# A change to a kernel

A Trainium2 kernel in raw Bass. Each change is traced through the code before it is run; then its result is given, and at the end why.

## The inputs

The reference program's inputs, by name, type and shape:

~~~text
L0_attn_x: float32 [16, 512, 128]
L0_attn_W_q: float32 [128, 128]
L0_attn_b_q: float32 [128]
L0_attn_W_k: float32 [128, 128]
L0_attn_b_k: float32 [128]
L0_attn_W_v: float32 [128, 128]
L0_attn_b_v: float32 [128]
L0_attn_W_o: float32 [128, 128]
L0_attn_b_o: float32 [128]
L0_attn_rel_k_table: float32 [5, 8]
L0_attn_rel_v_table: float32 [5, 8]
L0_ffn_router_w: float32 [8, 128]
L0_ffn_router_bias: float32 [8]
L0_ffn_sw1: float32 [128, 256]
L0_ffn_sw3: float32 [128, 256]
L0_ffn_sw2: float32 [256, 128]
L0_ffn_ew1: float32 [8, 128, 128]
L0_ffn_ew2: float32 [8, 128, 128]
~~~

## The kernel

This version passes the check below. Parts that the changes do not touch are left out, as marked.

~~~python
from contextlib import ExitStack
import numpy as np
import concourse.bass as bass
from concourse import mybir
F32 = mybir.dt.float32
F16 = mybir.dt.float16
BF16 = mybir.dt.bfloat16
U32 = mybir.dt.uint32
F32R = mybir.dt.float32r
ALU = mybir.AluOpType
ACT = mybir.ActivationFunctionType
AX = mybir.AxisListType
P = 128
NSEQ, SEQ = 16, 512
NT = SEQ // P
H, D = 16, 8
NPAIR, NGRP = H // 2, H // 4
SCALE = float(D) ** -0.5
EPS = 1e-5
M_UNIT = 16.0
MASKED = -1e30
HALF = P // 2
M_ROW = HALF - 1
# ... lines 24 to 32 stand in the diff
HALF_UNITS = NUNIT // 2
PROB_AT = {(pr, kt): (u, at) for u, parts in enumerate(E_UNITS) for pr, kt, at in parts}
AT = {"e_sums": 1, "av2": 2, "v1": 3, "v0": 5, "m1": 5, "av3": 6, "xT": 6, "s_tok": 7, "oT": 8, "q": 9,
      "av0": 10, "oproj": 10, "k": 10, "m0": 15, "av1": 17, "xn2": 18, "logits": 19}
STAGE = {"av2": "C", "e_sums": "A", "m1": "B", "s_tok": "A", "av3": "C", "v0": "A", "v1": "A", "oT": "C", "xT": "F",
# ... lines 38 to 40 left out
def ring_order(uses, units):
    return [what for _, what in sorted([(2 * AT[w] - 0.5, w) for w in uses] + [(i, f"{units}{i}") for i in range(NUNIT)])]
# ... lines 43 to 47 left out
CHAIN_DVE, CHAIN_POOL = 38, 14
class Step:
    def __init__(self, t0, u=None):
        self.t0, self.u = t0, u
        self.F, self.A, self.B, self.C = self._on(t0).values()
        self.f, self.a, self.b, self.c = t0, t0 - 1, t0 - 2, t0 - 3
    @staticmethod
    def _on(t):
        return {stage: 0 <= t - lag < NSEQ for lag, stage in enumerate("FABC")}
    def seq(self, s0):
        return s0 if self.u is None else self.u * 2 + s0
    def at(self, count, rate):
        return count if self.u is None else self.u * (2 * rate) + count
    def _uses(self, order, what):
        before = sum(self._on(t)[STAGE[w]] for t in range(self.t0) for w in order)
        return before + sum(self._on(self.t0)[STAGE[w]] for w in order[:order.index(what)])
# ... lines 64 to 76 left out
        return self.at(sum(self._on(t)[STAGE[w]] for t in range(self.t0) for w in E_RING), len(E_RING))
# ... lines 78 to 99 left out
EARLY = NSEQ - 2
# ... lines 101 to 108 left out
class Own:
    def __init__(self, eng, sem, per_step):
        self.eng, self.sem, self.per_step, self.n, self.base = eng, sem, per_step, 0, None
    def begin(self, st):
        if st.t0 == LOOP0:
            self.loop0 = self.n
        if st.t0 == LOOP0 + LOOP_STEPS:
            self.n = self.loop0 + self.per_step * LOOP_STEPS
        self.st = st
# ... lines 118 to 121 left out
    def begin_ffn(self, f):
        if f.s0 == 2 and f.u is not None:
# ... lines 124 to 126 left out
        self.st, self.first = Step(0, f.u), self.n
    def end(self):
        if LOOP0 <= self.st.t0 < NSEQ and self.per_step != self.n - self.first:
            raise AssertionError((self.n - self.first, self.per_step))
    def mark(self, ins):
        ins.then_inc(self.sem, 1)
        self.n += 1
    def settle(self, apart=None):
        self.eng.wait_ge(self.sem, self.st.at(self.n, self.per_step))
        if apart is not None:
            self.eng.sem_inc(apart, 1)
# ... lines 138 to 143 left out
def block_kernel(nc, x, W_q, b_q, W_k, b_k, W_v, b_v, W_o, b_o, rel_k, rel_v,
                 router_w, router_bias, sw1, sw3, sw2, ew1, ew2, out):
    ctx = ExitStack()
    with ctx:
        def sb(name, shape, dt=F32):
            return ctx.enter_context(nc.sbuf_tensor(name, shape, dt))
        def sem(name):
# ... lines 151 to 160 stand in the diff
        wk_in = sb("wk_in", [P, P])
        wq = sb("wq", [P, P])
        wk = sb("wk", [P, P])
        wv = sb("wv", [P, P])
# ... lines 165 to 186 left out
        gates_dram = nc.dram_tensor("gates_dram", [NSEQ * NE * NT, P], F32, kind="Internal").ap()
# ... lines 188 to 192 left out
        with ExitStack() as fronts:
            def sb_front(name, shape, dt=F32):
                return fronts.enter_context(nc.sbuf_tensor(name, shape, dt))
# ... lines 196 to 203 left out
            kl = sb_front("kl", [P, SEQ], F16)
            e0 = sb_front("e0", [P, SEQ])
            e1 = sb_front("e1", [P, SEQ])
        gate_rows = sb("gate_rows", [P, NE, SEQ])
# ... lines 208 to 214 stand in the diff
        p01 = sb("p01", [P, 2, NT, H])
        mT = [sb(f"mT{i}", [H // 2, SEQ], F16) for i in range(2)]
        v_near = sb("v_near", [P, 2, NT, P])
        pv_near = v_near
        vp = [sb(f"vp{i}", [P, NT, H, 32]) for i in range(2)]
        near = [sb(f"near{i}", [P, NT, P]) for i in range(2)]
        p_near = [sb(f"p_near{i}", [P, NT, H]) for i in range(2)]
# ... lines 222 to 242 left out
        one = [sb(f"one{i}", [P, NSEQ * NT, NE]) for i in range(2)]
# ... lines 244 to 248 left out
        with ExitStack() as attention:
            def sb_attention(name, shape, dt=F32):
                return attention.enter_context(nc.sbuf_tensor(name, shape, dt))
            qs0 = sb_attention("qs0", [P, NPAIR, SEQ], F16)
            ks0 = sb_attention("ks0", [P, NPAIR, SEQ], F16)
            sb_attention("apart", [P, NPAIR, SEQ], F16)
# ... lines 255 to 257 left out
            qs, ks = [qs0, qs1], [ks0, ks1]
# ... lines 259 to 275 left out
        ps_e = [ctx.enter_context(nc.psum_tensor(f"ps_e{i}", [P, SEQ], F32)) for i in range(RING)]
        ps_s = [ctx.enter_context(nc.psum_tensor(f"ps_s{i}", [P, SEQ], F32)) for i in range(RING)]
        ps_av = ctx.enter_context(nc.psum_tensor("ps_av", [P, SEQ], F32))
# ... lines 279 to 285 stand in the diff
            v_ready near_ready m16_ready mrow0 mrow1 d_ready p_ready
            p_masked av_full av_copied o_ready
            stats2 x1_ready stats3 xn2_ready xnT_stored
# ... lines 289 to 291 left out
        S = {n: sem(n) for n in names}
        x_loaded = [S["x_loaded0"], S["x_loaded1"], S["x_loaded2"]]
        stacks = [[S[f"stacks{par}{half}"] for half in range(2)] for par in range(2)]
        mrow = [S["mrow0"], S["mrow1"]]
        s_free = [S[f"s_free{i}"] for i in range(RING)]
        gate_in = [sem(f"gate_in{i}") for i in range(NE)]
        front = [ps_e[0], ps_e[1], ps_e[2], ps_s[0]]
# ... lines 299 to 305 stand in the diff
            return v.rearrange("(hf p4 b d) -> b hf d p4", hf=2, b=2, d=D)
        passed = {n: S["passed_" + n] for n in ("sp", "pool", "dve", "pe")}
        block = ctx.enter_context(nc.Block())
        @block.sync
        def _(sp):
            def load(dst, src):
                sp.dma_start(dst, src, allow_slow_non_contiguous=True).then_inc(S["qk_loaded"], 16)
            sp.dma_start(xr[:, 0, :].rearrange("p (i d) -> p i d", i=NT), x_v[:, 0]).then_inc(x_loaded[0], 16)
            for dst, src in ((wq_in, W_q), (wk_in, W_k)):
                load(dst[:, :], src)
            load(rk_all[:, :, :], rel_k[0:3, :].partition_broadcast(P))
            for dst, src in ((bq, b_q), (bk_in, b_k)):
                for c in range(4):
                    load(dst[32 * c:32 * c + 32, :], split_heads(src)[c // 2, c % 2])
            sp.dma_start(xr[:, 1, :].rearrange("p (i d) -> p i d", i=NT), x_v[:, 1]).then_inc(x_loaded[1], 16)
            xe_loaded = [S["xe_loaded0"], S["xe_loaded1"]]
            def load_xe(s, par):
                sp.dma_start(xeT[par][:, :], xnT_dram[s]).then_inc(xe_loaded[par], 16)
            def load_gate(s, e):
                rows = gates_dram.rearrange("(s e t) p -> s e (t p)", e=NE, t=NT)[s, e]
                sp.dma_start(gate_rows[:, e, :], rows.partition_broadcast(P)).then_inc(gate_in[e], 16)
            def stacks_out(st, s, half):
                par, prs = s % 2, slice(4 * half, 4 * half + 4)
                if s < 2:
                    sp.wait_ge(S["k_rows"], s + 1)
                    sp.wait_ge(S["q_rows"], s + 1)
                for stk, parts in ((qs[par], (qh, qh, ql, ql)), (ks[par], (kh, kl, kh, kl))):
                    if s == 0 and half == 0 and stk is ks[par]:
                        continue
                    for b in range(2):
                        for r, part in enumerate(parts):
                            lo = 64 * b + D * r
                            src = 64 * b + 32 * half
                            sp.dma_start(stk[lo:lo + D, prs, :], part[src:src + 32, :]).then_inc(stacks[par][half], 16)
            def maxima_out(st, s, half):
                wait_apart(sp, S["misc_free"], st.misc(f"m{half}") + 1, passed["sp"])
                for b in range(2):
                    row = HALF * b + M_ROW
                    sp.dma_start(qs[s % 2][row:row + 1, 4 * half:4 * half + 4, :],
                                 mT[half][b:H // 2:2, :]).then_inc(mrow[half], 16)
            def step(st):
# ... lines 347 to 351 left out
                if st.t0 == NSEQ + 1:
                    sp.wait_ge(S["e_full"], st.e_past())
                    for dst, src in ((w_first[:, 0:2, :], sw1.rearrange("d (c h) -> d c h", c=NC)),
# ... lines 355 to 358 left out
                        sp.dma_start(dst, src).then_inc(S["ffn_loaded"], 16)
# ... lines 360 to 369 left out
                if st.t0 == NSEQ + 2:
                    sp.wait_ge(S["gateT_copied"], 2)
                    full = EARLY // NT
                    rows = P * full
                    sp.dma_start(gates_dram[0:rows].rearrange("(g r) p -> r g p", r=P),
                                 gate_sb[:, 0:full, :]).then_inc(S["gates_stored"], 16)
                    sp.dma_start(gates_dram[rows:EARLY * NE * NT],
                                 gate_sb[0:EARLY * NE * NT - rows, full, :]).then_inc(S["gates_stored"], 16)
# ... lines 378 to 411 left out
        @block.gpsimd
        def _(pool):
            def zeros(ins):
# ... lines 415 to 422 stand in the diff
            zeros(pool.memset(e1[:, 0:1], MASKED / D))
# ... lines 424 to 434 stand in the diff
                                   pattern=[[-4, D], [-1, NPAIR // 2], [-64, 2]],
                                   channel_multiplier=1).then_inc(S["const_ready"], 1)
            pool.affine_select(out=m_col[:, :], in_=m_col[:, :], compare_op=ALU.not_equal, fill=-M_UNIT,
                               base=-M_ROW, pattern=[[0, 2]], channel_multiplier=1).then_inc(S["m_made"], 1)
# ... lines 439 to 444 stand in the diff
                pool.tensor_copy(rank[:, :], rank_i[:, :]).then_inc(S["ffn_const"], 1)
            own = Own(pool, S["pool_own"], CHAIN_POOL)
            def normalise(st, seq, dst, src, mv, var, rs, got):
                wait_apart(pool, S[got], st.at(seq + 1, 1), passed["pool"])
                own.mark(pool.tensor_scalar(var[:, :], mv[:, :, 1], 1.0, EPS, ALU.mult, ALU.add))
                own.mark(pool.tensor_tensor(dst, src, mv[:, :, 0:1].to_broadcast([P, NT, P]), ALU.subtract))
                own.settle()
                own.mark(pool.tensor_tensor(rs[:, :], var[:, :], neg_half[:, :], ALU.pow))
                own.settle()
                return pool.tensor_tensor(dst, dst, rs[:, :].unsqueeze(2).to_broadcast([P, NT, P]), ALU.mult)
            def tiles(v):
                return v.rearrange("p (t c) -> p t c", t=NT)
            def mask_tiles(st, lo, hi):
                for g, part in ((i // NU, i % NU) for i in range(lo, hi)):
                    last = {0: 3, 1: 3, 2: 5, 3: 9, 4: 9}[part]
# ... lines 460 to 462 left out
                    v = {0: pb[:, 0:4, 0:DIAG], 1: pb[:, 2:4, SEQ - P:SEQ], 2: halves[:, 8:12, 0:DIAG],
                         3: pb[:, 6:10, 0:DIAG], 4: pb[:, 8:10, SEQ - P:SEQ]}[part]
                    cols = [[0, 2], [1, P]] if part in (1, 4) else [[0, 4], [1, DIAG]]
                    pool.affine_select(out=v, in_=v, compare_op=ALU.is_ge, fill=0.0, base=-2,
                                       pattern=cols, channel_multiplier=-1).then_inc(S["p_masked"], 1)
# ... lines 468 to 471 left out
            def near_products(st):
                wait_apart(pool, S["kd_ready"], 2 * st.f + 2, passed["pool"])
                pool.tensor_tensor(e0[:, :], kd[1][:, :], qf[:, :], ALU.mult).then_inc(S["e_ready"], 1)
                pool.tensor_tensor(e1[:, 1:SEQ], kd[0][:, 0:SEQ - 1], qf[:, 1:SEQ], ALU.mult).then_inc(S["e_ready"], 1)
            def near_half(st, s, half):
# ... lines 477 to 481 left out
                hs = slice(half * 8, half * 8 + 8)
                cols = slice(half * 64, half * 64 + 64)
                for n in range(2):
                    a = v_near[:, n, :, cols].rearrange("p t (h d) -> p t h d", d=D)
                    o = pv_near[:, n, :, cols].rearrange("p t (h d) -> p t h d", d=D)
                    pb = p01[:, n, :, hs].unsqueeze(3).to_broadcast([P, NT, 8, D])
                    own.mark(pool.tensor_tensor(o, a, pb, ALU.mult))
                pool.tensor_tensor(p_near[s % 2][:, :, hs], p01[:, 0, :, hs], p01[:, 1, :, hs],
                                   ALU.add).then_inc(S["near_ready"], 1)
                own.settle()
                pool.tensor_tensor(near[s % 2][:, :, cols], pv_near[:, 0, :, cols], pv_near[:, 1, :, cols],
                                   ALU.add).then_inc(S["near_ready"], 1)
            def step(st):
                own.begin(st)
                def masks(lo, hi):
                    if st.B:
                        mask_tiles(st, lo, hi)
# ... lines 499 to 502 left out
                if st.F:
                    normalise(st, st.f, xn[:, :, :], tiles(xr[:, st.seq(st.f), :]), mv1, var1, rs1,
                              "stats1").then_inc(S["xn_ready"], 1)
# ... lines 506 to 511 stand in the diff
                    own.settle()
                    xv = xr[:, st.seq(st.c), :]
                    pool.tensor_tensor(xv, xv, y[:, :, :].rearrange("p i d -> p (i d)"),
                                       ALU.add).then_inc(S["x1_ready"], 1)
                if st.t0 == 1:
# ... lines 517 to 529 left out
            def end_var(f, seq, st0):
                need(pool, S["z4_ready"], f.at(st0, 1))
                wait_apart(pool, S["stats4"], f.at(st0 + 1, 1), passed["pool"])
                own2.mark(pool.tensor_scalar(var2[:, :], mv2[:, :, 1], 1.0, EPS, ALU.mult, ALU.add))
# ... lines 534 to 555 left out
            for part in end_parts.values():
                part(Ffn(NSEQ - 1), NSEQ - 1, 0)
        @block.scalar
        def _(act):
            def load(dst, src):
                act.dma_start(dst, src, allow_slow_non_contiguous=True).then_inc(S["attn_loaded"], 16)
# ... lines 562 to 565 left out
            load(rv0_col[:, :], rel_v[0, :].partition_broadcast(H))
# ... lines 567 to 569 left out
            def first_keys():
                act.wait_ge(S["k_rows"], 1)
                act.wait_ge(S["qk_split"], 2)
                for b in range(2):
                    for r, part in enumerate((kh, kl, kh, kl)):
                        lo = HALF * b + D * r
                        act.dma_start(ks0[lo:lo + D, 0:NPAIR // 2, :],
# ... lines 577 to 585 stand in the diff
                act.wait_ge(S["e_full"], n + 1)
                if i % (2 * NU) == 0:
                    need(act, S["av_full"], st.at(NGRP * st.b + g - 1, NGRP))
                act.activation(prob[g % 2][:, u, b, :], ps_e[bank][:, :], ACT.Exp,
                               scale=SCALE).then_inc(S["e_done"], 1)
            def xT_out(st):
                n, bank = st.e_use("xT")
                act.wait_ge(S["e_full"], n + 1)
                act.copy(xnT[:, 1:1 + SEQ], ps_e[bank][:, :]).then_inc(S["e_done"], 1)
            def q_out(st):
                n, bank = st.e_use("q")
                act.wait_ge(S["e_full"], n + 1)
                if st.t0 == 0:
                    act.wait_ge(S["const_ready"], N_QK_CONST)
# ... lines 600 to 604 left out
                act.activation(qh[:, :], ps_e[bank][:, :], ACT.Identity, bias=bq[:, :])
                act.activation(qf[:, :], ps_e[bank][:, :], ACT.Identity, bias=bq[:, :]).then_inc(S["e_done"], 1)
            def k_out(st):
                n, bank = st.e_use("k")
                act.wait_ge(S["e_full"], n + 1)
                act.activation(kh[:, :], ps_e[bank][:, :], ACT.Identity, bias=bk[:, :])
                act.activation(kf[:, :], ps_e[bank][:, :], ACT.Identity, bias=bk[:, :]).then_inc(S["e_done"], 1)
# ... lines 612 to 615 left out
            def v_out(st):
                n, bank = st.s_use("v0")
                act.wait_ge(S["s_full"], n + 1)
                need(act, S["av_full"], st.at(NGRP * (st.a - 1), NGRP))
                if st.u is None and st.a < 2:
                    act.wait_ge(S["v_rows"], 2 * st.a + 2)
                act.copy(vp[st.a % 2][:, :, :, 0:D].rearrange("p t h d -> p (t h) d"),
                         ps_s[bank][:, :].rearrange("p (c d) -> p c d", d=D)).then_inc(S["v_ready"], 1)
            def oT_out(st):
                n, bank = st.e_use("oT")
                act.wait_ge(S["e_full"], n + 1)
                need(act, S["xnT_stored"], st.at(16 * st.c, 16))
                act.copy(oT[:, :], ps_e[bank][:, :]).then_inc(S["e_done"], 1)
            def s_rows_out(st):
                act.wait_ge(S["misc_full"], st.misc("e_sums") + 1)
                act.copy(s_rows[:, :], ps_misc[0:64, :]).then_inc(S["misc_free"], 1)
            def av_out(st, s, g):
                act.wait_ge(S["av_full"], st.at(NGRP * s + g + 1, NGRP))
                act.copy(av_s[g % 2][:, :], ps_av[:, :]).then_inc(S["av_copied"], 1)
            def xn2T_out(st):
                act.wait_ge(S["misc_full"], st.misc("xn2") + 1)
                act.copy(xn2T[:, :], ps_misc[:, :]).then_inc(S["misc_free"], 1)
# ... lines 638 to 641 left out
            def mT_out(st, s, half):
# ... lines 643 to 645 left out
                act.copy(mT[half][:, :], ps_misc[:, :].bitcast(F16)[0:H // 2, 0:SEQ]).then_inc(S["misc_free"], 1)
            def p_near_exp(st, s, half):
                act.wait_ge(S["d_ready"], st.at(2 * s + half + 1, 2))
                need(act, S["near_ready"], st.at(4 * (s - 1) + 2 * half + 2, 4))
                hs = slice(half * 8, half * 8 + 8)
# ... lines 651 to 653 left out
            def gates_out(early):
                act.wait_ge(S["gateT_full"], 1 if early else 2)
                if early:
# ... lines 657 to 660 left out
                    act.copy(gate_sb[0:rest, full, :], gate_bank[0:rest, full * P:full * P + P]).then_inc(
                        S["gateT_copied"], 1)
                else:
                    act.wait_ge(S["gates_stored"], 32)
                    rest = (NSEQ - EARLY) * NE * NT
                    act.copy(gate_sb[0:rest, 0, :], ps_misc[0:rest, 0:P]).then_inc(S["gateT_copied"], 1)
# ... lines 667 to 729 left out
            def end_out(f, s):
                act.wait_ge(S["second_done"], f.at(len(UNITS) * (s + 1), len(UNITS)))
                act.copy(fT[:, :], ps_av[:, :]).then_inc(S["fT_ready"], 1)
            def high_half(f, i):
                act.wait_ge(S["hidden_ready"], f.at(i + 1, len(UNITS)))
                need(act, S["second_done"], f.at(i + 1 - HIDDEN, len(UNITS)))
                act.copy(hidden_high[hid(f, i)][:, :].bitcast(F32R), hidden[hid(f, i)][:, :]).then_inc(S["high_ready"], 1)
# ... lines 737 to 758 left out
        def _(dve):
            own = Own(dve, S["dve_own"], CHAIN_DVE)
            def ready(ins):
                ins.then_inc(S["const_ready"], 1)
            def key_buffers(i):
                dve.wait_ge(S["const_ready"], N_POOL_CONST)
                dve.tensor_copy(ks[i][:, :, :].bitcast(F32).rearrange("p n c -> p (n c)"), m_col[:, :].bitcast(
                    F32).to_broadcast([P, NPAIR * SEQ // 2])).then_inc(S["k_rows"], 1)
                dve.memset(qs[i][:, :, :].bitcast(F32), 0.0).then_inc(S["q_rows"], 1)
            def value_buffers(i):
                dve.memset(vp[i][:, :, :, :], 0.0).then_inc(S["v_rows"], 1)
                dve.wait_ge(S["v_rows"], 2 * i + 1)
                dve.memset(vp[i][:, :, :, D:D + 1], 1.0).then_inc(S["v_rows"], 1)
# ... lines 772 to 788 left out
            def other_constants():
# ... lines 790 to 792 left out
                for i in range(2):
                    ready(dve.tensor_tensor(dv[:, i, :].rearrange("p (h d) -> p h d", d=D),
                                            rv[:, i + 1, :].unsqueeze(1).to_broadcast([P, H, D]),
                                            rv[:, 0, :].unsqueeze(1).to_broadcast([P, H, D]), ALU.subtract))
                ready(dve.tensor_tensor(bias_v[:, :], bv_col[:, :].to_broadcast([P, P]),
                                        rv0_col[:, :].to_broadcast([P, P]), ALU.add))
                dve.wait_ge(S["const_ready"], N_CONST)
# ... lines 800 to 803 left out
            def bn(src, st_):
                for i in range(NT):
                    own.mark(dve.bn_stats(st_[:, i, :], src[:, i * P:i * P + P]))
            def aggregate(st_, mv, done):
                own.settle(passed["dve"])
                for i in range(NT):
                    last = dve.bn_aggr(mv[:, i, :], st_[:, i, :])
                    if i < NT - 1:
                        own.mark(last)
                last.then_inc(S[done], 1)
            def ln1_bn(st):
                dve.wait_ge(x_loaded[min(st.t0, 2)], 16)
                need(dve, S["xn_ready"], st.at(st.f, 1))
                bn(xr[:, st.seq(st.f), :], st1)
            def values_out(st, i):
                n, bank = st.s_use(f"v{i}")
                dve.wait_ge(S["s_full"], n + 1)
# ... lines 821 to 823 left out
                dve.tensor_tensor(v_near[:, i], ps_s[bank][:, :].rearrange("p (t c) -> p t c", t=NT),
                                  dv[:, 1 - i, :].unsqueeze(1).to_broadcast([P, NT, P]),
                                  ALU.add).then_inc(s_free[bank], 1)
            def s_max(st, i):
                g, u, b = i // (2 * NU), i % (2 * NU) // 2, 1 - i % 2
                n, bank = st.s_use(f"s{i}")
# ... lines 830 to 840 stand in the diff
                dve.wait_ge(S["misc_full"], st.misc("s_tok") + 1)
                src = ps_misc[:, 0:NT * 64].rearrange("p (t n r) -> p n t r", t=NT, n=2)[:, :, :, 0:H]
                for n in range(2):
                    last = dve.tensor_copy(s_tok[:, n], src[:, n])
                    if n == 0:
                        own.mark(last)
                last.then_inc(S["misc_free"], 1)
                dve.wait_ge(S["misc_free"], st.misc("s_tok") + 1)
            def max_half(st, s, half):
                hs = slice(half * 8, half * 8 + 8)
                then = st if half == 0 else Step(st.t0 - 1, st.u)
# ... lines 852 to 865 stand in the diff
                                                    ALU.mult, ALU.add)
                    if k == 0:
                        own.mark(last)
                last.then_inc(S["d_ready"], 1)
            def av_tok_out(st, s, g):
# ... lines 871 to 877 left out
                par = s % 2
                own.mark(dve.tensor_tensor(den[:, :, :], v[:, :, :, D], p_near[par][:, :, 4 * g:4 * g + 4], ALU.add))
                cols = slice(4 * g * D, 4 * g * D + 4 * D)
                dve.tensor_tensor(num[:, :, :, :], v[:, :, :, 0:D], near[par][:, :, cols].rearrange(
                    "p t (j d) -> p t j d", d=D), ALU.add).then_inc(S["misc_free"], 1)
                own.settle()
                own.mark(dve.reciprocal(rden[:, :, :], den[:, :, :]))
                own.settle()
                dve.wait_ge(S["misc_free"], st.misc(f"av{g}") + 1)
                dve.tensor_tensor(o_tok[:, :, cols].rearrange("p t (j d) -> p t j d", d=D), num[:, :, :, :],
                                  rden[:, :, :].unsqueeze(3).to_broadcast([P, NT, 4, D]),
                                  ALU.mult).then_inc(S["o_ready"], 1)
            def y_out(st):
                n, bank = st.s_use("oproj")
                dve.wait_ge(S["s_full"], n + 1)
                dve.tensor_tensor(y[:, :, :], ps_s[bank][:, :].rearrange("p (t c) -> p t c", t=NT),
                                  bo[:, :].unsqueeze(1).to_broadcast([P, NT, P]), ALU.add).then_inc(s_free[bank], 1)
# ... lines 895 to 1048 left out
            def split_rows_high(f, ahead):
                par = (f.s0 + ahead) % 2
                n = f.s0 + ahead
                dve.wait_ge([S["xe_loaded0"], S["xe_loaded1"]][par],
# ... lines 1053 to 1055 left out
            def split_rows_low(f, ahead):
                par = (f.s0 + ahead) % 2
# ... lines 1058 to 1071 left out
            def ffn(f):
# ... lines 1073 to 1075 left out
                for i, (kind, k) in enumerate(UNITS):
                    dve.wait_ge(S["act_ready"], f.at(i + 1, len(UNITS)))
                    need(dve, S["low_ready"], f.at(lows(i - HIDDEN), len(UNITS) - 1))
                    if kind == "c":
                        need(dve, S["hidden_ready"], f.at(i, len(UNITS)))
                        do(dve.scalar_tensor_tensor(silu2[:, :], tanh_u[:, :], 1.0, c_front[0][:, :], ALU.add, ALU.mult))
                        dve.scalar_tensor_tensor(hidden[hid(f, i)][:, :], silu2[:, :], 0.5, c_front[1][:, :], ALU.mult,
                                                 ALU.mult).then_inc(S["hidden_ready"], 1)
                    else:
                        dve.wait_ge(gate_in[k], f.at(16, 16))
                        dve.tensor_tensor(hidden[hid(f, i)][:, :], gate_rows[:, k, :], front[k % 4][:, :],
                                          ALU.mult).then_inc(S["hidden_ready"], 1)
# ... lines 1088 to 1108 left out
        def _(pe):
            def s_bank(st, what):
                bank = st.s_use(what)[1]
                need(pe, s_free[bank], st.s_turn(what))
                return ps_s[bank]
# ... lines 1114 to 1119 left out
            def exp_unit(st, i):
                g, u, b = i // (2 * NU), i % (2 * NU) // 2, i % 2
                par, rows = st.b % 2, slice(HALF * b, HALF * b + HALF)
                scores = e_bank(st, f"e{i}")
                if i % HALF_UNITS == 0:
                    pe.wait_ge(mrow[i // HALF_UNITS], st.at(32 * (st.b + 1), 32))
                for off, kt, at in E_UNITS[u]:
                    pr = 2 * g + off
                    last = pe.matmul(scores[:, at:at + WIDTH[kt]], ks[par][rows, pr, P * kt:P * kt + P],
                                     qs[par][rows, pr, P * kt:SEQ], start=True, stop=True)
                last.then_inc(S["e_full"], 1)
            def s_unit(st, i):
                par = st.a % 2
                if i % HALF_UNITS == 0:
                    pe.wait_ge(stacks[par][i // HALF_UNITS], st.at(256 * (st.a // 2 + 1), 128))
                if i == 0 and st.a < 2:
                    pe.wait_ge(S["k_rows"], st.a + 1)
                    pe.wait_ge(S["q_rows"], st.a + 1)
                scores = s_bank(st, f"s{i}")
                s_part(st, i, scores, 0)
                return scores
            def s_part(st, i, scores, n):
                g, u, b = i // (2 * NU), i % (2 * NU) // 2, 1 - i % 2
# ... lines 1143 to 1161 stand in the diff
                if kt == 0:
                    need(pe, S["av_copied"], st.at(NGRP * s + g, NGRP))
                    if g == 0:
                        pe.wait_ge(S["v_ready"], st.at(s + 1, 1))
                w = WIDTH[kt]
                for j in range(4):
                    u, at = PROB_AT[j // 2, kt]
                    last = pe.matmul(ps_av[32 * j:32 * j + 32, P * kt:SEQ], vp[par][:, kt, 4 * g + j, :],
# ... lines 1170 to 1173 left out
            def transposes(dst, src, unit, done):
                for i in range(NT):
                    last = pe.transpose(dst(i), src(i), unit)
                last.then_inc(done, 1)
            def x_transpose(st):
                u = e_bank(st, "xT")
                pe.wait_ge(S["xn_ready"], st.at(st.f + 1, 1))
                transposes(lambda i: u[:, i * P:i * P + P], lambda i: xn[:, i, :], ident[:, :], S["e_full"])
            def queries(st):
                u = e_bank(st, "q")
                pe.wait_ge(S["e_done"], st.e_use("xT")[0] + 1)
                if st.t0 == 0:
                    pe.wait_ge(S["const_ready"], N_QK_CONST)
# ... lines 1187 to 1190 left out
            def values(st, n):
# ... lines 1192 to 1195 left out
                last.then_inc(S["s_full"], 1)
# ... lines 1197 to 1200 left out
            def o_proj(st):
# ... lines 1202 to 1205 left out
                last.then_inc(S["s_full"], 1)
# ... lines 1207 to 1216 left out
            def m_transpose(st, s, half):
                m = misc(st, f"m{half}")[:, :].bitcast(F16)
                pe.wait_ge(S["m16_ready"], st.at(2 * s + half + 1, 2))
                transposes(lambda i: m[0:H // 2, i * P:i * P + P], lambda i: m16[:, i, half * 8:half * 8 + 8],
                           ident16[:, :], S["misc_full"])
            def av_transpose(st, s, g):
                m = misc(st, f"av{g}")
                pe.wait_ge(S["av_copied"], st.at(NGRP * s + g + 1, NGRP))
                transposes(lambda i: m[:, i * P:i * P + P], lambda i: av_s[g % 2][:, i * P:i * P + P],
                           ident[:, :], S["misc_full"])
            def xn2_transpose(st):
                m = misc(st, "xn2")
                pe.wait_ge(S["xn2_ready"], st.at(st.c + 1, 1))
                transposes(lambda i: m[:, i * P:i * P + P], lambda i: xn2[:, i, :], ident[:, :], S["misc_full"])
# ... lines 1231 to 1236 left out
            def gate_transposes(early):
                dst = gate_bank if early else ps_misc
# ... lines 1239 to 1241 left out
                lo, hi = (0, EARLY) if early else (EARLY, NSEQ)
                rows = gate[:, :, :, :].rearrange("p s e t -> p (s e t)")
                for i in range(lo, hi, NT):
                    n = NE * NT * min(NT, hi - i)
                    last = pe.transpose(dst[0:n, (i - lo) * NE * NT:(i - lo) * NE * NT + P],
                                        rows[:, NE * NT * i:NE * NT * i + n], ident[:, :])
                last.then_inc(S["gateT_full"], 1)
            def step(st):
                uses = {"av2": lambda: av_transpose(st, st.c, 2), "e_sums": lambda: e_sums(st),
                        "m1": lambda: m_transpose(st, st.b, 1), "s_tok": lambda: s_tok_transpose(st),
                        "av3": lambda: av_transpose(st, st.c, 3), "v0": lambda: values(st, 0), "v1": lambda: values(st, 1),
                        "oT": lambda: o_transpose(st), "xT": lambda: x_transpose(st), "oproj": lambda: o_proj(st),
                        "q": lambda: queries(st), "k": lambda: keys(st), "av0": lambda: av_transpose(st, st.b, 0),
                        "m0": lambda: m_transpose(st, st.a, 0), "av1": lambda: av_transpose(st, st.b, 1),
# ... lines 1256 to 1262 stand in the diff
                here = {"F": st.F, "A": st.A, "B": st.B, "C": st.C}
                if st.t0 == NSEQ + 2:
                    gate_transposes(True)
                for r in range(ROUNDS):
# ... lines 1267 to 1270 left out
                    both = [None, None]
                    if st.B:
                        exp_unit(st, 2 * r)
                    if st.A:
                        both[1] = s_unit(st, 2 * r)
                    if st.B:
# ... lines 1277 to 1287 stand in the diff
                        if g == 0 and st.C:
                            av_part(st, st.c, NGRP - 1, kt)
            pe.wait_ge(S["const_ready"], N_POOL_CONST)
            steps(pe, step)
            def first(f, i):
# ... lines 1293 to 1296 left out
                def product(out, w):
                    for j, (ws, xs) in enumerate(((w_high, xe_high), (w_high, xe_low), (w_low, xe_high))):
# ... lines 1299 to 1310 left out
            def second(f, i):
# ... lines 1312 to 1322 left out
                for j, (ws, hs) in enumerate(((w2_high, hidden_high), (w2_low, hidden_high), (w2_high, hidden_low))):
# ... lines 1324 to 1362 left out
        args.append(nc.dram_tensor(name, a.shape, mybir.dt.from_np(a.dtype), kind="ExternalInput").ap())
# ... lines 1364 to 1367 left out
~~~

## The check

Each version is built for the chip and then run in the instruction-level simulator with its race detector on. The run must end, and the outputs must be finite and agree with the reference within bounds. A version can fail by a data race, a semaphore race, a deadlock, NaN or inf, wrong values, a read of memory that it has not written, or a refusal by the build. The simulator fills memory that was never written with NaN and refuses most reads of bytes that still belong to an earlier tile.

## Change 1, to the kernel above

~~~diff
--- before.py
+++ after.py
@@ -24,9 +24,10 @@
 NE, HR, HS = 8, 128, 256
 NC = HS // P
 DIAG = P + 1
+QT0 = 12
 WIDTH = [SEQ - P * kt for kt in range(NT)]
 E_UNITS = [[(0, 0, 0)], [(0, 1, 0), (0, 3, 384)], [(0, 2, 0), (1, 2, 256)], [(1, 0, 0)], [(1, 1, 0), (1, 3, 384)]]
-S_UNITS = [[(0, 3, 0)], [(0, 0, 0), (0, 2, 128)], [(0, 1, 0), (1, 1, 256)], [(1, 3, 0)], [(1, 0, 0), (1, 2, 128)]]
+S_UNITS = [[(0, 3, 0)], [(0, 2, 0), (0, 0, 384)], [(0, 1, 0), (1, 1, 256)], [(1, 3, 0)], [(1, 2, 0), (1, 0, 384)]]
 NU = len(E_UNITS)
 ROUNDS = NU * NGRP
 NUNIT = 2 * ROUNDS
@@ -151,10 +152,9 @@
             return ctx.enter_context(nc.semaphore(name))
         ident = sb("ident", [P, P])
         ident16 = sb("ident16", [P, P], F16)
-        identb = sb("identb", [P, P], BF16)
-        maskb = sb("maskb", [P, DIAG], BF16)
-        identr = sb("identr", [P, P], BF16)
-        maskr = sb("maskr", [P, DIAG], BF16)
+        below = sb("below", [P, P], BF16)
+        below_r = sb("below_r", [P, P], BF16)
+        masked_at = sb("masked_at", [P, HALF + 1], BF16)
         head_sel = sb("head_sel", [P, D, NPAIR, 2])
         head_sum = sb("head_sum", [P, 32])
         wq_in = sb("wq_in", [P, P])
@@ -208,7 +208,7 @@
         sb("rest_of_fronts", [P, 2 * SEQ + 8])
         s_rows = sb("s_rows", [64, SEQ])
         s_tok = sb("s_tok", [P, 2, NT, H])
-        mx = sb("mx", [P, 13, H])
+        mx = sb("mx", [P, QT0 + NT, H])
         mxa = sb("mxa", [P, NT, H])
         m16 = sb("m16", [P, NT, H], F16)
         d01 = sb("d01", [P, 2, NT, H])
@@ -279,7 +279,7 @@
         ps_misc = ctx.enter_context(nc.psum_tensor("ps_misc", [P, SEQ], F32))
         names = """
             attn_loaded qk_loaded x_loaded0 x_loaded1 x_loaded2 const_made const_ready rolled bias_full bias_ready
-            m_made v_rows k_rows q_rows
+            m_made masked_made v_rows k_rows q_rows
             dve_own pool_own gate_own dve_own2 pool_own2 passed_sp passed_pool passed_dve passed_pe
             s_full s_free0 s_free1 s_free2 e_full e_done misc_full misc_free
             stats1 xn_ready qk_split kd_ready e_ready stacks00 stacks01 stacks10 stacks11
@@ -299,7 +299,7 @@
         c_front = [ps_s[1], ps_s[2]]
         gate_bank = ps_e[(Step(NSEQ + 2).e_use("oT")[1] + 1) % RING]
         N_QK_LOADS, N_ATTN_LOADS = 2 + 1 + 8, 2 + 1 + 5
-        N_CONST_MADE, N_POOL_CONST, N_QK_CONST, N_CONST = 10, 7, 7 + 6, 7 + 10
+        N_CONST_MADE, N_POOL_CONST, N_QK_CONST, N_CONST = 10, 6, 6 + 6, 6 + 10
         x_v = x.rearrange("b (i p) d -> p b i d", p=P)
         out_v = out.rearrange("b (i p) d -> p b i d", p=P)
         def split_heads(v):
@@ -415,8 +415,8 @@
                 ins.then_inc(S["const_made"], 1)
             zeros(pool.memset(ident[:, :], 0.0))
             zeros(pool.memset(ident16[:, :], 0.0))
-            zeros(pool.memset(identb[:, :], 0.0))
-            zeros(pool.memset(maskb[:, :], 0.0))
+            zeros(pool.memset(below[:, :], 1.0))
+            zeros(pool.memset(masked_at[:, :], 0.0))
             zeros(pool.memset(head_sel[:, :, :, :], 0.0))
             zeros(pool.memset(neg_half[:, :], -0.5))
             zeros(pool.memset(m_col[:, :], 0.0))
@@ -424,11 +424,11 @@
             zeros(pool.memset(xnT[:, 0:1], 0.0))
             zeros(pool.memset(head_sum[:, :], 0.0))
             pool.wait_ge(S["const_made"], N_CONST_MADE)
-            for m in (ident, ident16, identb):
+            for m in (ident, ident16):
                 pool.affine_select(out=m[:, :], in_=m[:, :], compare_op=ALU.not_equal, fill=1.0, base=0,
                                    pattern=[[-1, P]], channel_multiplier=1).then_inc(S["const_ready"], 1)
-            pool.affine_select(out=maskb[:, :], in_=maskb[:, :], compare_op=ALU.is_ge, fill=MASKED, base=-1,
-                               pattern=[[-1, DIAG]], channel_multiplier=1).then_inc(S["const_ready"], 1)
+            pool.affine_select(out=below[:, :], in_=below[:, :], compare_op=ALU.is_ge, fill=0.0, base=0,
+                               pattern=[[-1, P]], channel_multiplier=1).then_inc(S["const_ready"], 1)
             for half in range(2):
                 v = head_sel[:, :, 4 * half:4 * half + 4, :]
                 pool.affine_select(out=v, in_=v, compare_op=ALU.not_equal, fill=1.0, base=-32 * half,
@@ -439,6 +439,14 @@
             pool.wait_ge(S["m_made"], 1)
             pool.affine_select(out=m_col[:, :], in_=m_col[:, :], compare_op=ALU.not_equal, fill=-M_UNIT,
                                base=-M_ROW - HALF, pattern=[[0, 2]], channel_multiplier=1).then_inc(S["const_ready"], 1)
+            def masked_columns():
+                for i, (base, columns) in enumerate(((0, slice(0, HALF)), (-HALF, slice(0, HALF)),
+                                                     (1 - HALF, slice(HALF, HALF + 1)), (1 - P, slice(HALF, HALF + 1)))):
+                    v = masked_at[:, columns]
+                    pool.affine_select(out=v, in_=v, compare_op=ALU.not_equal, fill=MASKED, base=base,
+                                       pattern=[[-1 if i < 2 else 0, v.shape[1]]],
+                                       channel_multiplier=1).then_inc(S["masked_made"], 1)
+                    pool.wait_ge(S["masked_made"], i + 1)
             def selectors():
                 pool.iota(rank_i[:, :], pattern=[[-1, NE]], base=NE, channel_multiplier=0).then_inc(S["ffn_const"], 1)
                 pool.wait_ge(S["ffn_const"], 1)
@@ -506,6 +514,8 @@
                 masks(2, 10)
                 if st.F:
                     split(st)
+                if st.t0 == 0:
+                    masked_columns()
                 masks(10, 12)
                 if st.C:
                     own.mark(normalise(st, st.c, y[:, :, :], y[:, :, :], mv2, var2, rs2, "stats2"))
@@ -577,9 +587,8 @@
                                       part[HALF * b:HALF * b + 32, :]).then_inc(stacks[0][0], 16)
             def roll_halves():
                 act.wait_ge(S["const_ready"], N_POOL_CONST)
-                for dst, src in ((identr, identb), (maskr, maskb)):
-                    act.copy(dst[0:HALF, :], src[HALF:P, :]).then_inc(S["rolled"], 1)
-                    act.copy(dst[HALF:P, :], src[0:HALF, :]).then_inc(S["rolled"], 1)
+                act.copy(below_r[0:HALF, :], below[HALF:P, :]).then_inc(S["rolled"], 1)
+                act.copy(below_r[HALF:P, :], below[0:HALF, :]).then_inc(S["rolled"], 1)
             def exp_unit(st, i):
                 g, u, b = i // (2 * NU), i % (2 * NU) // 2, i % 2
                 n, bank = st.e_use(f"e{i}")
@@ -830,11 +839,11 @@
                 scores, (off, qt, _) = ps_s[bank][:, :], S_UNITS[u][0]
                 h = 2 * (2 * g + off) + b
                 if len(S_UNITS[u]) == 1:
-                    out, src = mx[:, qt, h:h + 1], scores
+                    out, src = mx[:, QT0 + qt, h:h + 1], scores
                 elif u == 2:
-                    out, src = mx[:, qt, h:h + 3:2], scores.rearrange("p (n c) -> p n c", n=2)
+                    out, src = mx[:, QT0 + qt, h:h + 3:2], scores.rearrange("p (n c) -> p n c", n=2)
                 else:
-                    out, src = mx[:, 0:13:4, h], scores.rearrange("p (n c) -> p n c", n=NT)
+                    out, src = mx[:, 0:QT0 + 1:4, h], scores.rearrange("p (n c) -> p n c", n=NT)
                 dve.wait_ge(S["s_full"], n + 1)
                 dve.tensor_reduce(out, src, AX.X, ALU.max).then_inc(s_free[bank], 1)
             def s_tok_out(st):
@@ -852,14 +861,14 @@
                 for i in range(RING):
                     what = f"s{HALF_UNITS * (half + 1) - 1 - i}"
                     dve.wait_ge(s_free[then.s_use(what)[1]], then.s_turn(what) + 1)
-                own.mark(dve.tensor_reduce(mx[:, 2, hs], mx[:, 4:13:4, hs].rearrange("p r h -> p h r"), AX.X, ALU.max))
+                own.mark(dve.tensor_reduce(mx[:, QT0 + 2, hs], mx[:, 0:QT0:4, hs].rearrange("p r h -> p h r"), AX.X, ALU.max))
                 own.settle()
-                own.mark(dve.tensor_tensor(mxa[:, :, hs], mx[:, 0:NT, hs], s_tok[:, 0, :, hs], ALU.max))
+                own.mark(dve.tensor_tensor(mxa[:, :, hs], mx[:, QT0:, hs], s_tok[:, 0, :, hs], ALU.max))
                 own.settle()
-                own.mark(dve.tensor_tensor(mx[:, 0:NT, hs], mxa[:, :, hs], s_tok[:, 1, :, hs], ALU.max))
+                own.mark(dve.tensor_tensor(mx[:, QT0:, hs], mxa[:, :, hs], s_tok[:, 1, :, hs], ALU.max))
                 own.settle()
                 need(dve, S["p_ready"], st.at(2 * (s - 1) + half + 1, 2))
-                dve.tensor_scalar(m16[:, :, hs], mx[:, 0:NT, hs], 1.0 / M_UNIT, None, ALU.mult).then_inc(S["m16_ready"], 1)
+                dve.tensor_scalar(m16[:, :, hs], mx[:, QT0:, hs], 1.0 / M_UNIT, None, ALU.mult).then_inc(S["m16_ready"], 1)
                 dve.wait_ge(S["m16_ready"], st.at(2 * s + half + 1, 2))
                 for k in range(2):
                     last = dve.scalar_tensor_tensor(d01[:, k, :, hs], m16[:, :, hs], -M_UNIT, s_tok[:, k, :, hs],
@@ -1143,19 +1152,26 @@
                 par, rows = st.a % 2, slice(HALF * b, HALF * b + M_ROW)
                 off, qt, at = S_UNITS[u][n]
                 pe.matmul(scores[:, at:at + P * (qt + 1)], qs[par][rows, 2 * g + off, P * qt:P * qt + P],
-                          ks[par][rows, 2 * g + off, 0:P * (qt + 1)], start=True, stop=False)
-            def s_masks(u, both, n):
-                _, qt, at = S_UNITS[u][n]
-                lo, hi = at + max(P * (qt + 1) - DIAG, 0), at + P * (qt + 1)
-                last = [None, None]
-                for eye, far in ((identb, maskb), (identr, maskr)):
+                          ks[par][rows, 2 * g + off, 0:P * (qt + 1)], start=(n == 0), stop=False)
+            def diagonals(bank, u, part):
+                n = len(S_UNITS[u])
+                apart = SEQ // 2 if u == 2 else P
+                if part == 0 and u != 2:
+                    blocks = bank[:, SEQ - 1 - n * P:SEQ - 1].rearrange("p (n c) -> p n c", n=n)
+                    return blocks[:, :, 0:HALF]
+                blocks = bank[:, SEQ - n * apart:SEQ].rearrange("p (n c) -> p n c", n=n)
+                at = apart - HALF - 1 if part else apart - P - 1
+                return blocks[:, :, at:at + HALF + part]
+            def s_masks(u, both):
+                n = len(S_UNITS[u])
+                for part in range(2):
                     for b in (1, 0):
                         rows = slice(HALF * b, HALF * b + HALF)
-                        last[b] = pe.matmul(both[b][:, lo:hi], eye[rows, :], far[rows, DIAG - (hi - lo):DIAG],
-                                            start=False, stop=eye is identr)
-                if n == len(S_UNITS[u]) - 1:
-                    last[1].then_inc(S["s_full"], 1)
-                    last[0].then_inc(S["s_full"], 1)
+                        columns = masked_at[rows, 0:HALF + part].unsqueeze(1).to_broadcast([HALF, n, HALF + part])
+                        last = pe.matmul(diagonals(both[b], u, part), (below if b == part else below_r)[rows, :],
+                                         columns, start=False, stop=(part == 1))
+                        if part == 1:
+                            last.then_inc(S["s_full"], 1)
             def av_part(st, s, g, kt):
                 par = s % 2
                 pe.wait_ge(S["p_masked"], st.at(NU * NGRP * s + NU * (g + 1), NU * NGRP))
@@ -1256,7 +1272,8 @@
                         "xn2": lambda: xn2_transpose(st), "logits": lambda: logits(st)}
                 if st.t0 == 1:
                     pe.wait_ge(S["const_ready"], N_CONST)
-                    pe.wait_ge(S["rolled"], 4)
+                    pe.wait_ge(S["rolled"], 2)
+                    pe.wait_ge(S["masked_made"], 4)
                     pe.matmul(ps_av[:, 0:P], bias_v[:, :], wo[:, :], start=True, stop=True).then_inc(S["bias_full"], 1)
                 if st.t0 == 2:
                     pe.wait_ge(S["bias_ready"], 1)
@@ -1277,11 +1294,10 @@
                         exp_unit(st, 2 * r + 1)
                     if st.A:
                         both[0] = s_unit(st, 2 * r + 1)
-                        s_masks(u, both, 0)
                         for n in range(1, len(S_UNITS[u])):
                             for i in range(2):
                                 s_part(st, 2 * r + i, both[1 - i], n)
-                            s_masks(u, both, n)
+                        s_masks(u, both)
                     for kt in {1: (0,), 2: (1, 2,), 3: (3,)}.get(u, ()):
                         if g > 0 and st.B:
                             av_part(st, st.b, g - 1, kt)
~~~

### Trace

1. Hunks in order.
- Constants: `QT0 = 12` is new. `S_UNITS` for u=1 and u=4 becomes (qt 2 at 0, qt 0 at 384).
- SBUF: `identb`, `maskb`, `identr`, `maskr` go; `below`, `below_r` [P,128] and `masked_at` [P,65] come, all BF16. `mx` grows from 13 to 16 rows.
- Semaphores: `masked_made` is added; `N_POOL_CONST` goes 7→6, `N_QK_CONST` 13→12, `N_CONST` 17→16.
- Pool: memsets of `below` (1.0) and `masked_at` (0), one fewer identity select, a select on `below`, and `masked_columns()` at t0=0.
- ScalarE: two `rolled` copies instead of four.
- VectorE: `s_max` and `max_half` index `mx` through `QT0`.
- TensorE: `start=(n == 0)`, `diagonals`, a new `s_masks`, `rolled` wait 2, `masked_made` wait 4, and one mask call per unit pair.

2. Constant counts. `zeros` runs on ident, ident16, below, masked_at, head_sel, neg_half, m_col, e1, xnT and head_sum: 10, equal to `N_CONST_MADE`. Pool increments of `const_ready` are ident and ident16 (2), below (1), head_sel (2) and the last m_col select (1): 6. The old sum was 3+1+2+1=7, so the new constant matches. The VectorE shares of 6 and 10 are unchanged. Some of those `ready` lines are left out, but the printed `other_constants` part adds three and then waits `N_CONST`. No count is left short.

3. What was the old mask? `maskb[p,c]` held MASKED where p-c-1<0, so identity times it masked c>=q, where c=0 is key P*qt-1. In the new form, `below[p,q]` keeps 1 where p-q>=0. A rhs column with one MASKED at p=c gives MASKED exactly for q<=c. The rule is the same, provided c=128 uses p=127, since q<=127 always holds.

4. Are the `masked_at` selects right?
- i=0: p-j=0 fills p=0..63 at column p.
- i=1: base -64 fills p=64+j.
- i=2: column 64, base -63, fills p=63.
- i=3: base -127 fills p=127.

Each half therefore has one MASKED per column in 0..63, plus column 64 on its last row. Pattern lengths `v.shape[1]` are 64 and 1. Shapes and fills fit.

5. Which rows are paired?
- Part 0, b=0: `below[0:64]` with masked rows 0..63, so c=0..63.
- Part 0, b=1: `below_r[64:128]`, a copy of `below[0:64]`; masked row 64+j meets logical row j.
- Part 1, b=1: `below[64:128]`, c=64+j; column 64 meets p=127.
- Part 1, b=0: `below_r[0:64]` = `below[64:128]`; column 64 meets row 63, a copy of 127.

All four are correct. Both operands start on the same partition, 0 or 64. Zero times -1e30 is zero, so unmasked scores stay intact.

6. Do `diagonals` hit the right columns?
- u=0 (and u=3): c=0 lies at column 383. Part 0 slices 383:511 and takes 64: 383..446. Part 1 slices 384:512 at 63: 447..511.
- u=1 (and u=4): part 0 slices 255:511 into two blocks: 255..318 and 383..446. Part 1 gives 319..383 and 447..511. For qt=2, c=0 is column 255 and c=128 is 383. For qt=0, c=1 is column 384.
- u=2: apart=256, at=127: 127..190 and 383..446; part 1 at=191: 191..255 and 447..511.

7. Suspicion: in u=1 the second block begins at 383, a column of qt=2's keys. Does it spoil a score? It is c=0, MASKED only for q=0, so it lands on query 256, key 383. That key is already masked for every q by c=128 of qt=2. The sum is about -2e30, finite and never a maximum over a valid score. The suspicion closes with the reordered `S_UNITS`, which puts qt=2 just before qt=0.

8. Accumulation bits. The n=1 product now has start=False. Does it add to stale data? For u=1, n=0 writes columns 0..383 on 128 partitions with start. The Trainium skill's PSUM page says such a write clears the bits of the whole 2 KiB bank in the quadrants written, and that later groups on disjoint columns then overwrite. Columns 384..511 are therefore overwritten. A second start would instead have cleared 0..383 before the masks. In u=2, columns 256..511 follow the same rule. All masks come after both parts, and every masked column has its bit set by then.

9. Bank identity and row tiles. `both[1]` comes from unit 2r with b=1, `both[0]` from 2r+1 with b=0, and `s_part(..., both[1 - i], n)` matches. Each bank gets products from only one row half. Moving operands are [64, n, 64 or 65], at most 130 columns, BF16 on both sides. A zero step repeats only a source; output elements are distinct.

10. `s_full`. Increments come at part 1 with b=1 first, then b=0: two per pair, in unit order as `s_max` waits for `n + 1`. The skill's TensorE page has matmuls complete in program order, so the part-1 completion covers parts before it. VectorE cannot enter early.

11. `mx`. For u=1, four blocks of 128 go to 0:13:4 = rows 0, 4, 8, 12. The first three are qt=2 partials and row 12 is QT0+0. u=0 writes row 15; u=2 writes row 13 at heads h and h+2. `max_half` reduces 0:12:4 = 0, 4, 8 into row 14, settles, and then uses rows 12..15, a count of NT=4. All four rows are written before the read, behind the `s_free` waits and settles. Re-use by the next sequence follows the `m16_ready` wait after the last `mx` read. Own marks are unchanged, so `CHAIN_DVE` holds.

12. New Pool block. `masked_columns` is preceded by `wait_ge(const_made, 10)`, which covers the memset. Each select is followed by its own `masked_made` wait, so the rewrites of column 64 are ordered. It adds no `own.mark`. It sits at t0=0 behind `split`, whose inputs are stage-F work of the same step. TensorE waits for 4 only at t0=1. Is there a cycle? Nothing printed in Pool's t0=0 step needs TensorE's t0=1. `s_masks` first runs when A holds, t0=1, after the `rolled` 2 and `masked_made` 4 waits.

13. Roll copies. ScalarE waits for const_ready 6, which includes `below`, and makes two increments. `rolled` 2 is reachable and covers both halves.

14. Space and alignment. Raw bytes per partition: removed 256+258+256+258=1028; added 256+256+130+192=834. Usage falls. `masked_at` is 130 bytes, so an unpadded allocator would leave the FP32 `head_sel` off a 4-byte boundary. The `2 * SEQ + 8` size of `rest_of_fronts` suggests 32-byte padding, but the allocator itself is not printed. This remains a small residual doubt.

15. Forecast. No ordering, count or index fault came out. The riskiest new access is the start=False second product with the mask spill onto column 383. It is closed by `start=(n == 0)` clearing the whole bank and by key 383 being masked already. The version should pass.

Verdict before the run: it passes the check (chance of passing: 88 in 100).

### Result

The version passed the check. It also gave the right result on a Trainium2 chip.

## Why change 1 passed

A near version failed with a data race:

~~~text
RaceCondition: Serialization hazard (Pool instruction with Q7 core 4 reading SBUF partitions 64-79 then Pool instruction with Q7 core 0 reading SBUF partitions 64-79): the earlier instruction is Pool instruction #18 and engine Pool is only synchronized with Pool instructions through #14 when the current instruction issues; two Q7 cores both reading, or both writing, the same 16 SBUF partitions at the same time can corrupt data and hang the Pool engine (seen on trn2 hardware). Make the Pool engine wait for the earlier instruction's completion before it issues the current one.
Earlier instruction:
[cut]
~~~

From that version to this one (the hunks that bear on the fault; 3 others are left out):

~~~diff
--- before.py
+++ after.py
@@ -430,11 +430,4 @@
             pool.affine_select(out=below[:, :], in_=below[:, :], compare_op=ALU.is_ge, fill=0.0, base=0,
                                pattern=[[-1, P]], channel_multiplier=1).then_inc(S["const_ready"], 1)
-            for b in range(2):
-                rows = slice(HALF * b, HALF * b + HALF)
-                v, end = masked_at[rows, 0:HALF], masked_at[rows, HALF:HALF + 1]
-                pool.affine_select(out=v, in_=v, compare_op=ALU.not_equal, fill=MASKED, base=0,
-                                   pattern=[[-1, HALF]], channel_multiplier=1).then_inc(S["const_ready"], 1)
-                pool.affine_select(out=end, in_=end, compare_op=ALU.not_equal, fill=MASKED, base=1 - HALF,
-                                   pattern=[[0, 1]], channel_multiplier=1).then_inc(S["const_ready"], 1)
             for half in range(2):
                 v = head_sel[:, :, 4 * half:4 * half + 4, :]
@@ -447,4 +440,12 @@
             pool.affine_select(out=m_col[:, :], in_=m_col[:, :], compare_op=ALU.not_equal, fill=-M_UNIT,
                                base=-M_ROW - HALF, pattern=[[0, 2]], channel_multiplier=1).then_inc(S["const_ready"], 1)
+            def masked_columns():
+                for i, (base, columns) in enumerate(((0, slice(0, HALF)), (-HALF, slice(0, HALF)),
+                                                     (1 - HALF, slice(HALF, HALF + 1)), (1 - P, slice(HALF, HALF + 1)))):
+                    v = masked_at[:, columns]
+                    pool.affine_select(out=v, in_=v, compare_op=ALU.not_equal, fill=MASKED, base=base,
+                                       pattern=[[-1 if i < 2 else 0, v.shape[1]]],
+                                       channel_multiplier=1).then_inc(S["masked_made"], 1)
+                    pool.wait_ge(S["masked_made"], i + 1)
             def selectors():
                 pool.iota(rank_i[:, :], pattern=[[-1, NE]], base=NE, channel_multiplier=0).then_inc(S["ffn_const"], 1)
@@ -514,4 +515,6 @@
                 if st.F:
                     split(st)
+                if st.t0 == 0:
+                    masked_columns()
                 masks(10, 12)
                 if st.C:
~~~

The place most easily broken is the Pool code that builds `masked_at`. The near version ran its selects on halves, `masked_at[rows, 0:HALF]` with `rows` starting at 64 for b=1. Q7 cores are counted from the operand's start partition, so core 0 reads partitions 64-79 there. A full-height select starting at 0 gives those partitions to core 4. The near block stood right after the full-height `below` select, with no wait between them.

The message names this rule: core 4, then core 0, both reading 64-79, with Pool synchronized only through #14 while the earlier instruction is #18. The pair is cut; it is likely the `below` select and the first b=1 select.

This version takes `v = masked_at[:, columns]` in `masked_columns()`, so every select starts at partition 0 and each core keeps its own partitions. The lower half's diagonal comes from `base` -HALF instead of a row slice. Each select is also followed by `pool.wait_ge(S["masked_made"], i + 1)`, and the call stands in the step with `st.t0 == 0`. Whether full height without those waits would pass is not run. The masks and `start=(n == 0)` hold as well.

The trace in hindsight. Step 12 came nearest: it quoted the waits after each select, but used them only to order rewrites of column 64. Step 4 worked out the full-height selects correctly, yet neither step asked which Q7 core serves which partitions. Step 15 therefore chose the second product and column 383 as the riskiest access, not the Pool selects. The recounts agree: 6 Pool increments, mask columns 255..318, 319..383, 383..446 and 447..511 for u=1, 1028 bytes removed against 834 added.

Step 12 rested on the left-out body of `split`, step 2 on left-out `ready` lines, and step 14 guessed at padding. The pass, with the right result on the chip, settles the alignment doubt and the counts for this build.

To carry over. When a change adds Pool instructions on a partition slice that starts above 0, recount the Q7 cores from that start and check for a completion wait against neighbouring Pool instructions whose cores differ on the same partitions.
